# A change to a kernel

A Trainium2 kernel in Tile for eight cores. Each change is traced through the code before it is run; then its result is given, and at the end why.

## The inputs

From the reference program:

~~~python
kernel_name = 'mk_prb_d1_jaxref_r8_1775c2'
~~~

The reference program's inputs, by name, type and shape, before any split over the cores:

~~~text
L0_attn_hidden_states: bfloat16 [8, 256, 128]
L0_attn_Wq: bfloat16 [128, 128]
L0_attn_Wf: bfloat16 [128, 128]
L0_attn_Wi: bfloat16 [128, 128]
L0_attn_g_weight: bfloat16 [128]
L0_attn_Wo: bfloat16 [128, 128]
L0_ffn_centroids: bfloat16 [8, 128]
L0_ffn_Wp: bfloat16 [128, 128]
L0_ffn_bp: bfloat16 [128]
L0_ffn_W1: bfloat16 [8, 128, 512]
L0_ffn_b1: bfloat16 [8, 512]
L0_ffn_W2: bfloat16 [8, 512, 128]
L0_ffn_b2: bfloat16 [8, 128]
~~~

## The kernel

This version passes the check below.

~~~python
import concourse.bass as bass
import concourse.tile as tile
from concourse import mybir
from concourse.libnrt import (
    PhysicalAddress,
    get_dma_mask_from_physical,
    logical_to_physical_core_id,
)
F32 = mybir.dt.float32
F16 = mybir.dt.float16
BF16 = mybir.dt.bfloat16
U32 = mybir.dt.uint32
ALU = mybir.AluOpType
ACT = mybir.ActivationFunctionType
ENG = mybir.EngineType
H = 8
DK = 16
D = 128
T = 256
E = 8
F = 512
PE_BIAS = (0, 1, 2)
NTOK = 12
def input_shard_spec():
    return {"L0_attn_hidden_states": (("core_a", "core_b", "hbm"), None, None)}
def kernel(tc: tile.TileContext, ins: dict, outs: list) -> None:
    nc = tc.nc
    out = outs[0]
    x_d = ins["L0_attn_hidden_states"]
    V, S, P, PE, SP = nc.vector, nc.scalar, nc.gpsimd, nc.tensor, nc.sync
    with (
        tc.sbuf_pool(name="const", bufs=1) as cp,
        tc.sbuf_pool(name="work", bufs=1) as wp,
        tc.psum_pool(name="ph", bufs=2) as php,
        tc.psum_pool(name="py", bufs=2) as pyp,
        tc.psum_pool(name="pd", bufs=3) as pdp,
        tc.psum_pool(name="po", bufs=1) as pop,
        tc.manual_schedule(engines={ENG.PE, ENG.Activation, ENG.DVE, ENG.Pool, ENG.SP}),
    ):
        x = cp.tile([128, 2, D], BF16, name="x")
        wf = cp.tile([D, D], BF16, name="wf")
        wq = cp.tile([D, D], BF16, name="wq")
        wi = cp.tile([D, D], BF16, name="wi")
        wo = cp.tile([D, D], BF16, name="wo")
        wpj = cp.tile([D, D], BF16, name="wpj")
        gw = cp.tile([D, 1], BF16, name="gw")
        bp = cp.tile([D, 1], BF16, name="bp")
        cen = cp.tile([128, D], BF16, name="cen")
        b1r = cp.tile([128, F], BF16, name="b1r")
        otk = cp.tile([128, 2, H, DK], BF16, name="otk")
        b1c = cp.tile([128, E, 4], BF16, name="b1c")
        b2 = cp.tile([128, 2, D], BF16, name="b2")
        w1 = cp.tile([D, E, F], BF16, name="w1")
        w2 = cp.tile([128, E, 4, D], BF16, name="w2")
        land = cp.tile([128, 8, 2 * D], BF16, name="land")
        onesf = cp.tile([128, 128], F32, name="onesf")
        onesb = cp.tile([128, 1], BF16, name="onesb")
        identf = cp.tile([128, 128], F32, name="identf")
        identb = cp.tile([128, 128], BF16, name="identb")
        iden16 = cp.tile([128, 128], F16, name="iden16")
        bo = cp.tile([128, H], BF16, name="bo")
        bow = cp.tile([128, H, DK], BF16, name="bow")
        zb = cp.tile([128, 144], BF16, name="zb")
        pwn = cp.tile([128, 2], F32, name="pwn")
        pwh = cp.tile([128, 4], F32, name="pwh")
        epst = cp.tile([128, 1], F32, name="epst")
        iot = cp.tile([128, E], U32, name="iot")
        xT = cp.tile([D, T + 1], F16, name="xT")
        dx = cp.tile([D, T], F16, name="dx")
        wie = cp.tile([D, DK, H, DK], BF16, name="wie")
        dum = cp.tile([128, 512], BF16, name="dum")
        scr = cp.tile([128, 2], F32, name="scr")
        combp = wp.tile([128, 128], F32, name="combp")
        w1v = ins["L0_ffn_W1"].rearrange("e d f -> d e f")
        w2v = ins["L0_ffn_W2"].rearrange("e (p j) d -> p e j d", j=4)
        SP.dma_start(out=x[:], in_=x_d[0].rearrange("(p i) d -> p i d", i=2))
        V.memset(cen[:].bitcast(U32), 0)
        S.dma_start(out=cen[0:E, :], in_=ins["L0_ffn_centroids"][:, :])
        SP.dma_start(out=wi[:], in_=ins["L0_attn_Wi"][:, :])
        S.dma_start(out=wf[:], in_=ins["L0_attn_Wf"][:, :])
        V.memset(dum[:].bitcast(U32), 0)
        V.memset(epst[:], 1e-5)
        V.memset(xT[:, 0:1], 0.0)
        V.memset(b1r[:].bitcast(U32), 0)
        V.memset(land[:].bitcast(F32), 0.0)
        V.memset(onesb[:], 1.0)
        SP.dma_start(out=wpj[:], in_=ins["L0_ffn_Wp"][:, :])
        SP.dma_start(out=wq[:], in_=ins["L0_attn_Wq"][:, :])
        SP.dma_start(out=bp[:], in_=ins["L0_ffn_bp"][:].rearrange("(p o) -> p o", o=1))
        SP.dma_start(out=w1[:, 0:1], in_=w1v[:, 0:1])
        SP.dma_start(out=b1r[0:E, :], in_=ins["L0_ffn_b1"][:, :])
        SP.dma_start(out=w2[:, 0:1], in_=w2v[:, 0:1])
        SP.dma_start(out=b1c[:], in_=ins["L0_ffn_b1"].rearrange("e (p j) -> p e j", j=4))
        SP.dma_start(out=w1[:, 1:3], in_=w1v[:, 1:3])
        SP.dma_start(out=w2[:, 1:3], in_=w2v[:, 1:3])
        SP.dma_start(out=w1[:, 3:5], in_=w1v[:, 3:5])
        SP.dma_start(out=w2[:, 3:5], in_=w2v[:, 3:5])
        SP.dma_start(out=gw[:], in_=ins["L0_attn_g_weight"][:].rearrange("(p o) -> p o", o=1))
        SP.dma_start(out=w1[:, 5:8], in_=w1v[:, 5:8])
        SP.dma_start(out=wo[:], in_=ins["L0_attn_Wo"][:, :])
        SP.dma_start(out=w2[:, 5:8], in_=w2v[:, 5:8])
        P.memset(onesf[:], 1.0)
        P.affine_select(out=identf[:], in_=onesf[:], pattern=[[-1, 128]], compare_op=ALU.is_equal,
                        fill=0.0, base=0, channel_multiplier=1)
        P.tensor_copy(iden16[:], identf[:])
        P.tensor_copy(identb[:], identf[:])
        P.memset(pwn[:], -0.5)
        P.memset(pwh[:], 0.5)
        P.memset(zb[:], 0.0)
        P.memset(bo[:], 0.125)
        P.affine_select(out=bo[:], in_=bo[:], pattern=[[-DK, H]], compare_op=ALU.is_ge,
                        fill=0.0, base=0, channel_multiplier=1)
        P.affine_select(out=bo[:], in_=bo[:], pattern=[[DK, H]], compare_op=ALU.is_ge,
                        fill=0.0, base=DK - 1, channel_multiplier=-1)
        P.iota(iot[:], pattern=[[1, E]], base=0, channel_multiplier=0)
        P.memset(b2[:].bitcast(U32), 0)
        P.memset(combp[:], 0.0)
        P.memset(otk[:], 0.0)
        for i in range(2):
            SP.dma_start(out=b2[8 * i : 8 * i + 8, i], in_=ins["L0_ffn_b2"][:, :])
        S.activation(scr[:, 0:1], epst[:], ACT.Sqrt)
        warm = php.tile([128, 512], F32, name="warm", tag="h")
        for _ in range(8):
            PE.matmul(warm[:], lhsT=dum[:, 0:128], rhs=dum[:], start=True, stop=True)
        cj = wp.tile([128, D], F16, name="cj")
        cs = wp.tile([128, 1], F32, name="cs")
        cm_ = wp.tile([128, 1], F32, name="cm_")
        ci = wp.tile([128, 1], F32, name="ci")
        csq = wp.tile([128, D], BF16, name="csq")
        wiv = wi[:].rearrange("d (h j) -> d j h", j=DK)
        def widen(c, eng):
            dst = wie[:, 4 * c : 4 * c + 4]
            src = wiv[:, 4 * c : 4 * c + 4].unsqueeze(3).to_broadcast([D, 4, H, DK])
            eng.tensor_copy(dst, src)
        st = wp.tile([128, 2, 6], F32, name="st")
        mv = wp.tile([128, 2, 2], F32, name="mv")
        for i in range(2):
            V.bn_stats(out=st[:, i], in_=x[:, i])
        for i in range(2):
            V.bn_aggr(out=mv[:, i], in_=st[:, i])
        V.scalar_tensor_tensor(csq[:], in0=cen[:], scalar=1.0, in1=cen[:], op0=ALU.mult, op1=ALU.mult,
                               accum_out=cs[:])
        P.tensor_scalar(cm_[:], cs[:], 1e-14, None, op0=ALU.max)
        P.tensor_tensor(ci[:], cm_[:], pwn[:, 0:1], op=ALU.pow)
        P.tensor_scalar(ci[:], ci[:], 0.95, 1.0, op0=ALU.mult, op1=ALU.min)
        widen(0, P)
        P.tensor_scalar(cj[:], cen[:], ci[:], None, op0=ALU.mult)
        widen(1, P)
        P.tensor_copy(zb[:, 15:143:DK], bo[:])
        P.tensor_copy(bow[:], bo[:].unsqueeze(2).to_broadcast([128, H, DK]))
        widen(2, P)
        widen(3, P)
        sd = wp.tile([128, 2], F32, name="sd")
        rstd = wp.tile([128, 2], F32, name="rstd")
        S.activation(sd[:], mv[:, :, 1], ACT.Sqrt, bias=epst[:])
        S.activation(scr[:, 1:2], epst[:], ACT.Gelu)
        V.reciprocal(rstd[:], sd[:])
        xn = wp.tile([128, 2, D], F16, name="xn")
        for i in range(2):
            V.tensor_scalar(xn[:, i], x[:, i], mv[:, i, 0:1], rstd[:, i : i + 1],
                            op0=ALU.subtract, op1=ALU.mult)
        xtp = [pop.tile([D, 128], F16, name="xtp0", tag="o"), pyp.tile([D, 128], F16, name="xtp1", tag="y")]
        for i in range(2):
            PE.transpose(xtp[i][:], xn[:, i], iden16[:])
        rps = pdp.tile([128, 3, 16], F32, name="rps", tag="d")
        PE.matmul(rps[:, 2, 0:8], lhsT=cs[:].to_broadcast([128, 128]), rhs=identf[:, 0:8], start=True, stop=True)
        xTt = xT[:, 1 : T + 1]
        V.tensor_copy(xT[:, 1 : T + 1 : 2], xtp[0][:])
        S.activation(xT[:, 2 : T + 1 : 2], xtp[1][:], ACT.Copy)
        fps = pdp.tile([128, T], F32, name="fps", tag="d")
        PE.matmul(fps[:], lhsT=wf[:], rhs=xTt, start=True, stop=True)
        V.tensor_tensor(dx[:], xT[:, 0:T], xTt, op=ALU.subtract)
        xp = pyp.tile([D, T], F32, name="xp", tag="y")
        PE.matmul(xp[:], lhsT=wpj[:], rhs=xTt, start=True, stop=True)
        qps = pyp.tile([128, T], F32, name="qps", tag="y")
        PE.matmul(qps[:], lhsT=wq[:], rhs=xTt, start=True, stop=True)
        tf = wp.tile([128, T], F32, name="tf")
        a = wp.tile([128, T], F32, name="a")
        tq = wp.tile([128, T], F32, name="tq")
        q = wp.tile([128, T], BF16, name="q")
        bpf = wp.tile([D, 1], F32, name="bpf")
        xps = wp.tile([D, T], F16, name="xps")
        xpq = wp.tile([D, T], BF16, name="xpq")
        dtiles = {}
        def dpair(j2):
            dps = pdp.tile([128, 2, T], F32, name="dps", tag="d")
            for jj in range(2):
                PE.matmul(dps[:, jj], lhsT=wie[:, 2 * j2 + jj].rearrange("d h k -> d (h k)"), rhs=dx[:],
                          start=True, stop=True)
            dtiles[j2] = dps
        us = wp.tile([128, DK, T], BF16, name="us")
        qus = wp.tile([128, DK, T], BF16, name="qus")
        def scan(j):
            V.tensor_tensor_scan(us[:, j], dtiles[j // 2][:, j % 2], a[:], 0.0, op0=ALU.add, op1=ALU.mult)
        def qmul(j, eng, n=1):
            if n == 1:
                eng.tensor_tensor(qus[:, j], us[:, j], q[:], op=ALU.mult)
            else:
                eng.tensor_tensor(qus[:, j : j + n], us[:, j : j + n],
                                  q[:].unsqueeze(1).to_broadcast([128, n, T]), op=ALU.mult)
        hps_of = {}
        hs = wp.tile([128, 2 * E, 2, T], BF16, name="hs")
        def mm1(n):
            e, h2 = divmod(n, 2)
            hps = php.tile([128, 2, T], F32, name="hps", tag="h")
            for k in range(2):
                j = 2 * h2 + k
                if e in PE_BIAS:
                    PE.matmul(hps[:, k], lhsT=b1r[:, j::4], rhs=identb[:, e : e + 1].to_broadcast([128, T]),
                              start=True, stop=False)
                PE.matmul(hps[:, k], lhsT=w1[:, e, j::4], rhs=xTt, start=e not in PE_BIAS, stop=True)
            hps_of[n] = hps
        def gelu(n):
            e, h2 = divmod(n, 2)
            if e in PE_BIAS:
                S.activation(hs[:, n], hps_of[n][:], ACT.Gelu)
            else:
                for k in range(2):
                    S.activation(hs[:, n, k], hps_of[n][:, k], ACT.Gelu,
                                 bias=b1f[:, e, 2 * h2 + k : 2 * h2 + k + 1])
        yps = {}
        def mm2(n):
            e, h2 = divmod(n, 2)
            g = e // 2
            if n % 4 == 0:
                yps[g] = pyp.tile([128, 2, 2, D], F32, name="yps", tag="y")
            for i in range(2):
                for k in range(2):
                    PE.matmul(yps[g][:, e % 2, i], lhsT=hs[:, n, k, i::2], rhs=w2[:, e, 2 * h2 + k],
                              start=(n % 4 == 0 and i == 0 and k == 0),
                              stop=(n % 4 == 3 and i == 1 and k == 1), skip_group_check=True)
        def red(j):
            if j < NTOK:
                for i in range(2):
                    PE.matmul(otok[:, i, :, j], lhsT=qus[:, j, i::2], rhs=bo[:], start=True, stop=True)
            else:
                PE.matmul(ops, lhsT=zb[:, 15 - j : 143 - j], rhs=qus[:, j], start=False, stop=(j == DK - 1),
                          skip_group_check=True)
        yc = wp.tile([128, E // 2, 2, 2, D], BF16, name="yc")
        def combine(g, eng):
            if eng is S:
                for e2 in range(2):
                    for i in range(2):
                        S.activation(yc[:, g, e2, i], yps[g][:, e2, i], ACT.Copy,
                                     scale=comb[:, i, 2 * g + e2 : 2 * g + e2 + 1])
            else:
                eng.tensor_tensor(yc[:, g], yps[g][:],
                                  comb[:, :, 2 * g : 2 * g + 2].rearrange("p i e -> p e i").unsqueeze(3)
                                  .to_broadcast([128, 2, 2, D]), op=ALU.mult)
        def gather(g):
            for e2 in range(2):
                PE.matmul(rest_ps, lhsT=identb[:],
                          rhs=yc[:, g, e2].rearrange("p i d -> p (i d)"), start=False,
                          stop=(g == 3 and e2 == 1), skip_group_check=True)
        rt = wp.tile([128, 2, 9], F32, name="rt")
        ss = wp.tile([128, 2], F32, name="ss")
        sm = wp.tile([128, 2], F32, name="sm")
        xn2 = wp.tile([128, 2], F32, name="xn2")
        omx = wp.tile([128, 2], F32, name="omx")
        cn2 = wp.tile([128, E], F32, name="cn2")
        omc = wp.tile([128, E], F32, name="omc")
        base = wp.tile([128, 2, E], F32, name="base")
        df = wp.tile([128, 2, E], F32, name="df")
        dn = wp.tile([128, 2, E], F32, name="dn")
        na = wp.tile([128, 2, E], F32, name="na")
        mx = wp.tile([128, 2, 8], F32, name="mx")
        mi = wp.tile([128, 2, 8], U32, name="mi")
        ar = wp.tile([128, 2, 2], F32, name="ar")
        zm = wp.tile([128, 2, 2], F32, name="zm")
        z = wp.tile([128, 2, 2], F32, name="z")
        rc = wp.tile([128, 2], F32, name="rc")
        tw = wp.tile([128, 2, 2], F32, name="tw")
        cm = wp.tile([128, 2, 2, E], F32, name="cm")
        comb = combp[:, 0:16].rearrange("p (i e) -> p i e", i=2)
        cT = wp.tile([D, E], F16, name="cT")
        b1f = wp.tile([128, E, 4], F32, name="b1f")
        gwf = wp.tile([D, 1], F32, name="gwf")
        wog = wp.tile([D, D], BF16, name="wog")
        qv = wp.tile([128, T], BF16, name="qv")
        S.activation(bpf[:], bp[:], ACT.Copy)
        S.activation(tf[:], fps[:], ACT.Tanh, scale=0.5)
        S.activation(xps[:], xp[:], ACT.Identity, bias=bpf[:])
        S.activation(xpq[:], xp[:], ACT.Square, bias=bpf[:])
        V.tensor_scalar(cn2[:], rps[:, 2, 0:8], 0.9025, None, op0=ALU.min)
        V.tensor_scalar(omc[:], rps[:, 2, 0:8], 0.9025, 1.0, op0=ALU.min, op1=ALU.subtract)
        V.tensor_scalar(a[:], tf[:], 0.5, 0.5, op0=ALU.mult, op1=ALU.add)
        dpair(0)
        mm1(0)
        ctp = pdp.tile([D, 128], F16, name="ctp", tag="d")
        PE.transpose(ctp[:], cj[:], iden16[:])
        S.activation(cT[:], ctp[:, 0:E], ACT.Copy)
        S.activation(tq[:], qps[:], ACT.Tanh, scale=0.5)
        for i in range(2):
            PE.matmul(rps[:, i, 0:1], lhsT=xpq[:, i::2], rhs=onesb[:], start=True, stop=True)
        for i in range(2):
            PE.matmul(rps[:, i, 1:9], lhsT=xps[:, i::2], rhs=cT[:], start=True, stop=True)
        mm1(1)
        dpair(1)
        scan(0)
        gelu(0)
        V.tensor_scalar(ss[:], rps[:, 0:2, 0], 1e-14, None, op0=ALU.max)
        V.tensor_scalar(xn2[:], rps[:, 0:2, 0], 0.9025, None, op0=ALU.min)
        V.tensor_copy(rt[:, :, 0:8], rps[:, 0:2, 1:9])
        P.tensor_tensor(sm[:], ss[:], pwn[:], op=ALU.pow)
        P.tensor_scalar(sm[:], sm[:], -1.9, -2.0, op0=ALU.mult, op1=ALU.max)
        P.tensor_tensor(df[:], rt[:, :, 0:8], sm[:].unsqueeze(2).to_broadcast([128, 2, E]), op=ALU.mult)
        scan(1)
        gelu(1)
        V.scalar_tensor_tensor(dn[:], in0=xn2[:].unsqueeze(2).to_broadcast([128, 2, E]), scalar=1.0,
                               in1=omc[:].unsqueeze(1).to_broadcast([128, 2, E]), op0=ALU.subtract, op1=ALU.mult)
        V.tensor_tensor(base[:], xn2[:].unsqueeze(2).to_broadcast([128, 2, E]),
                        cn2[:].unsqueeze(1).to_broadcast([128, 2, E]), op=ALU.add)
        V.tensor_scalar(dn[:], dn[:], 1e-7, None, op0=ALU.add)
        V.scalar_tensor_tensor(q[:], in0=tq[:], scalar=1.0, in1=qps[:], op0=ALU.add, op1=ALU.mult)
        V.reciprocal(dn[:], dn[:])
        P.tensor_tensor(df[:], df[:], base[:], op=ALU.add)
        P.tensor_tensor(df[:], df[:], dn[:], op=ALU.mult)
        P.tensor_scalar(na[:], df[:], 5e-8, -2.0, op0=ALU.max, op1=ALU.mult)
        mm1(2)
        scan(2)
        gelu(2)
        dpair(2)
        mm1(3)
        mm2(0)
        vq = pop.tile([128, 2, T], F32, name="vq", tag="o")
        PE.matmul(vq[:, 0], lhsT=wi[:], rhs=xTt, start=True, stop=True)
        PE.matmul(vq[:, 1], lhsT=bow[:].rearrange("p h k -> p (h k)"), rhs=q[:], start=True, stop=True)
        vsb = wp.tile([128, T], F32, name="vsb")
        P.tensor_copy(b1f[:], b1c[:])
        qmul(0, P)
        scan(3)
        for i in range(2):
            V.max(out=mx[:, i], in_=na[:, i])
        V.scalar_tensor_tensor(zm[:], in0=mx[:, :, 0:2], scalar=-2.0, in1=mx[:, :, 0:2], op0=ALU.add, op1=ALU.mult)
        P.tensor_scalar(ar[:], mx[:, :, 0:2], -1.0, 1.0, op0=ALU.mult, op1=ALU.add)
        P.tensor_tensor(z[:], zm[:], pwh[:].rearrange("p (a b) -> p a b", a=2), op=ALU.pow)
        gelu(3)
        S.activation(vsb[:], vq[:, 0], ACT.Copy)
        mm1(4)
        mm2(1)
        scan(4)
        V.tensor_tensor(qv[:], vq[:, 1], vsb[:], op=ALU.mult)
        otok = pop.tile([128, 2, H, DK], F32, name="otok", tag="o")
        P.tensor_tensor(z[:], z[:], ar[:], op=ALU.add)
        gelu(4)
        dpair(3)
        mm1(5)
        mm2(2)
        scan(5)
        V.reciprocal(rc[:], z[:, :, 1])
        V.max_index(out=mi[:, 0], in_max=mx[:, 0], in_values=na[:, 0])
        V.tensor_tensor(rc[:], rc[:], z[:, :, 0], op=ALU.mult)
        V.max_index(out=mi[:, 1], in_max=mx[:, 1], in_values=na[:, 1])
        V.tensor_scalar(tw[:, :, 0], rc[:], 1.0, None, op0=ALU.add)
        V.tensor_tensor(cm[:], iot[:].unsqueeze(1).unsqueeze(1).to_broadcast([128, 2, 2, E]),
                        mi[:, :, 0:2].unsqueeze(3).to_broadcast([128, 2, 2, E]), op=ALU.is_equal)
        V.reciprocal(tw[:, :, 0], tw[:, :, 0])
        P.tensor_copy(gwf[:], gw[:])
        gelu(5)
        mm1(6)
        mm2(3)
        scan(6)
        V.tensor_tensor(tw[:, :, 1], rc[:], tw[:, :, 0], op=ALU.mult)
        gelu(6)
        for j in range(1, 7):
            qmul(j, P)
        dpair(4)
        mm1(7)
        mm2(4)
        red(0)
        scan(7)
        V.tensor_tensor(cm[:], cm[:], tw[:].unsqueeze(3).to_broadcast([128, 2, 2, E]), op=ALU.mult)
        qmul(7, P)
        gelu(7)
        mm1(8)
        mm2(5)
        scan(8)
        V.tensor_tensor(comb, cm[:, :, 0], cm[:, :, 1], op=ALU.add)
        qmul(8, P)
        gelu(8)
        combine(0, S)
        dpair(5)
        mm1(9)
        mm2(6)
        red(1)
        scan(9)
        qmul(9, P)
        gelu(9)
        mm1(10)
        mm2(7)
        red(2)
        scan(10)
        qmul(10, P)
        gelu(10)
        dpair(6)
        mm1(11)
        red(3)
        mm2(8)
        scan(11)
        combine(1, V)
        qmul(11, P)
        gelu(11)
        S.activation(wog[:], wo[:], ACT.Copy, scale=gwf[:])
        mm1(12)
        mm2(9)
        red(4)
        scan(12)
        qmul(12, P)
        gelu(12)
        dpair(7)
        mm1(13)
        mm2(10)
        red(5)
        rest_t = pdp.tile([128, T], F32, name="rest_ps", tag="d")
        rest_ps = rest_t[:]
        PE.matmul(rest_ps, lhsT=identb[:], rhs=x[:].rearrange("p i d -> p (i d)"),
                  start=True, stop=False, skip_group_check=True)
        gather(0)
        scan(13)
        gelu(13)
        mm1(14)
        mm2(11)
        red(6)
        gather(1)
        scan(14)
        gelu(14)
        qmul(13, V, 2)
        mm1(15)
        red(7)
        mm2(12)
        red(8)
        gelu(15)
        mm2(13)
        cbp = php.tile([128, 128], F32, name="cbp", tag="h")
        PE.transpose(cbp[:], combp[:], identf[:])
        cbT = wp.tile([128, 128], BF16, name="cbT")
        S.activation(cbT[:], cbp[:], ACT.Copy)
        mm2(14)
        red(9)
        mm2(15)
        red(10)
        red(11)
        combine(2, S)
        scan(15)
        qmul(15, V)
        S.activation(otk[:, :, :, 0:NTOK], otok[:, :, :, 0:NTOK], ACT.Copy)
        S.activation(scr[:, 0:1], epst[:], ACT.Sqrt)
        ops_t = pdp.tile([128, T], F32, name="ops", tag="d")
        ops = ops_t[:]
        PE.matmul(ops, lhsT=identb[:], rhs=qv[:], start=True, stop=False, skip_group_check=True)
        for j in range(NTOK, DK - 1):
            red(j)
        for i in range(2):
            PE.matmul(ops[:, i::2], lhsT=otk[:, i].rearrange("p h j -> p (h j)"), rhs=identb[:],
                      start=False, stop=False, skip_group_check=True)
        red(15)
        for i in range(2):
            PE.matmul(rest_ps[:, 128 * i : 128 * i + 128], lhsT=cbT[:], rhs=b2[:, i], start=False, stop=False,
                      skip_group_check=True)
        gather(2)
        combine(3, V)
        osb = wp.tile([128, T], BF16, name="osb")
        osq = wp.tile([128, T], BF16, name="osq")
        V.tensor_copy(osb[:], ops)
        S.activation(osq[:], ops, ACT.Square)
        os2 = php.tile([128, 2], F32, name="os2", tag="h")
        for i in range(2):
            PE.matmul(os2[:, i : i + 1], lhsT=osq[:, i::2], rhs=onesb[:], start=True, stop=True)
        rs = wp.tile([128, 2], F32, name="rs")
        S.activation(rs[:], os2[:], ACT.Sqrt, scale=1.0 / D, bias=epst[:])
        aps = pdp.tile([128, 2, D], F32, name="aps", tag="d")
        for i in range(2):
            PE.matmul(aps[:, i], lhsT=osb[:, i::2], rhs=wog[:], start=True, stop=True)
        gather(3)
        V.reciprocal(rs[:], rs[:])
        att = wp.tile([128, 2, D], F32, name="att")
        for i in range(2):
            S.activation(att[:, i], aps[:, i], ACT.Copy, scale=rs[:, i : i + 1])
        mine = wp.tile([128, 2, D], BF16, name="mine")
        for i in range(2):
            V.tensor_tensor(mine[:, i], rest_ps[:, D * i : D * i + D], att[:, i], op=ALU.add)
        outv = out.rearrange("r (p i) d -> p r (i d)", i=2)
        mine_f = mine[:].rearrange("p i d -> p (i d)")
        SP.dma_start(out=outv[:, 0], in_=mine_f)
        with tc.collective(replica_groups=[list(range(8))], shared_outs=[land[:]], sems=1) as cc:
            for arm in tc.SwitchCoreId([mybir.EngineType.Pool]):
                rank = arm.logical % 8
                base = arm.logical - rank
                root = logical_to_physical_core_id(base, arm.node_id_4, trn_type="TRN2")
                phys = int(arm) % 128
                if rank == 0:
                    total = 0
                    for r in range(1, 8):
                        src = logical_to_physical_core_id(base + r, arm.node_id_4, trn_type="TRN2")
                        total += bin(get_dma_mask_from_physical(src, root)).count("1")
                    cc.wait_entry_barrier(synchronizes=[land[:]])
                    cc.wait_inc(cc.sems[0], total, acquire=[land[:]])
                else:
                    pa = PhysicalAddress.from_phys(root, node_id=arm.node_id_4)
                    cc.remote_dma(land[:, rank, :], mine_f, remote_sem=cc.sems[0], pid=pa.pnc,
                                  routing_id=pa.rid, dma_engine_mask=get_dma_mask_from_physical(phys, root))
        SP.dma_start(out=outv[:, 1:8], in_=land[:, 1:8])
~~~

## The check

Each version is built for the chip and then run in the instruction-level simulator with its race detector on. The run must end, and the outputs must be finite and agree with the reference within bounds. A version can fail by a data race, a semaphore race, a deadlock, NaN or inf, wrong values, a read of memory that it has not written, or a refusal by the build. The simulator fills memory that was never written with NaN and refuses most reads of bytes that still belong to an earlier tile. Tile gives a tile its slot at its first write; tiles of one tag take their slots in the order in which the code first writes them, while other ready work may be reordered; a deadlock over slots is found when the kernel is built. The race detector takes semaphore waits and drains, with what follows from them, as order. Queue order serves between TensorE's matmuls and transposes, except in the row-tile case below; on another engine it does not order a compute instruction's write after an earlier compute instruction's read, whatever the distance. It also counts as data races, when nothing orders them, two engines on one PSUM bank and 32-partition quadrant, reads included; two matmuls from different row tiles of one tiling mode into one bank and quadrant; and two Pool instructions in which different Q7 cores both read or both write the same 16 partitions, the cores being counted from each operand's start partition. A wait on an engine's compute instruction covers its earlier compute instructions. Most reads of SBUF or PSUM bytes last written under another tensor's name are refused, padding included.

## Change 1, to the kernel above

~~~diff
--- before.py
+++ after.py
@@ -19,7 +19,7 @@
 T = 256
 E = 8
 F = 512
-PE_BIAS = (0, 1, 2)
+PE_BIAS = (0,)
 NTOK = 12
 def input_shard_spec():
     return {"L0_attn_hidden_states": (("core_a", "core_b", "hbm"), None, None)}
@@ -237,16 +237,17 @@
                 PE.matmul(ops, lhsT=zb[:, 15 - j : 143 - j], rhs=qus[:, j], start=False, stop=(j == DK - 1),
                           skip_group_check=True)
         yc = wp.tile([128, E // 2, 2, 2, D], BF16, name="yc")
-        def combine(g, eng):
+        def combine(g, eng, e2s=(0, 1)):
             if eng is S:
-                for e2 in range(2):
+                for e2 in e2s:
                     for i in range(2):
                         S.activation(yc[:, g, e2, i], yps[g][:, e2, i], ACT.Copy,
                                      scale=comb[:, i, 2 * g + e2 : 2 * g + e2 + 1])
             else:
-                eng.tensor_tensor(yc[:, g], yps[g][:],
-                                  comb[:, :, 2 * g : 2 * g + 2].rearrange("p i e -> p e i").unsqueeze(3)
-                                  .to_broadcast([128, 2, 2, D]), op=ALU.mult)
+                lo, n = e2s[0], len(e2s)
+                eng.tensor_tensor(yc[:, g, lo : lo + n], yps[g][:, lo : lo + n],
+                                  comb[:, :, 2 * g + lo : 2 * g + lo + n].rearrange("p i e -> p e i").unsqueeze(3)
+                                  .to_broadcast([128, n, 2, D]), op=ALU.mult)
         def gather(g):
             for e2 in range(2):
                 PE.matmul(rest_ps, lhsT=identb[:],
@@ -378,7 +379,6 @@
         V.tensor_tensor(comb, cm[:, :, 0], cm[:, :, 1], op=ALU.add)
         qmul(8, P)
         gelu(8)
-        combine(0, S)
         dpair(5)
         mm1(9)
         mm2(6)
@@ -392,6 +392,7 @@
         scan(10)
         qmul(10, P)
         gelu(10)
+        combine(0, S)
         dpair(6)
         mm1(11)
         red(3)
@@ -426,43 +427,41 @@
         gelu(14)
         qmul(13, V, 2)
         mm1(15)
-        red(7)
+        for j in range(7, NTOK):
+            red(j)
+        S.activation(otk[:, :, :, 0:NTOK], otok[:, :, :, 0:NTOK], ACT.Copy)
         mm2(12)
-        red(8)
         gelu(15)
-        mm2(13)
         cbp = php.tile([128, 128], F32, name="cbp", tag="h")
         PE.transpose(cbp[:], combp[:], identf[:])
         cbT = wp.tile([128, 128], BF16, name="cbT")
         S.activation(cbT[:], cbp[:], ACT.Copy)
-        mm2(14)
-        red(9)
-        mm2(15)
-        red(10)
-        red(11)
-        combine(2, S)
-        scan(15)
-        qmul(15, V)
-        S.activation(otk[:, :, :, 0:NTOK], otok[:, :, :, 0:NTOK], ACT.Copy)
         S.activation(scr[:, 0:1], epst[:], ACT.Sqrt)
         ops_t = pdp.tile([128, T], F32, name="ops", tag="d")
         ops = ops_t[:]
         PE.matmul(ops, lhsT=identb[:], rhs=qv[:], start=True, stop=False, skip_group_check=True)
+        mm2(13)
+        mm2(14)
+        for i in range(2):
+            PE.matmul(ops[:, i::2], lhsT=otk[:, i].rearrange("p h j -> p (h j)"), rhs=identb[:],
+                      start=False, stop=False, skip_group_check=True)
         for j in range(NTOK, DK - 1):
             red(j)
-        for i in range(2):
-            PE.matmul(ops[:, i::2], lhsT=otk[:, i].rearrange("p h j -> p (h j)"), rhs=identb[:],
-                      start=False, stop=False, skip_group_check=True)
+        scan(15)
+        qmul(15, V)
+        mm2(15)
         red(15)
         for i in range(2):
             PE.matmul(rest_ps[:, 128 * i : 128 * i + 128], lhsT=cbT[:], rhs=b2[:, i], start=False, stop=False,
                       skip_group_check=True)
+        combine(2, V)
         gather(2)
-        combine(3, V)
         osb = wp.tile([128, T], BF16, name="osb")
         osq = wp.tile([128, T], BF16, name="osq")
         V.tensor_copy(osb[:], ops)
         S.activation(osq[:], ops, ACT.Square)
+        combine(3, S, e2s=(0,))
+        combine(3, V, e2s=(1,))
         os2 = php.tile([128, 2], F32, name="os2", tag="h")
         for i in range(2):
             PE.matmul(os2[:, i : i + 1], lhsT=osq[:, i::2], rhs=onesb[:], start=True, stop=True)
~~~

### Trace

1. The diff in order.
   - `PE_BIAS` shrinks to `(0,)`, so e = 1 and 2 change path in `mm1` (PE, tag h) and `gelu` (Activation, reads `b1f`).
   - `combine` gains `e2s`, so the vector form slices `yc`, `yps[g]` and `comb`.
   - `combine(0, S)` moves from after `gelu(8)` to after `gelu(10)` (tag y).
   - In the tail, `red(7)` to `red(11)` are grouped, the `otk` copy moves up, `mm2(13)` to `mm2(15)` are respaced, and the first `ops` matmul (tag d) comes earlier.
   - The `otk` matmuls now precede `red(12)` to `red(14)`, and `scan(15)` and `qmul(15, V)` follow them.
   - `combine(2, ...)` goes to V, and `combine(3, ...)` is split between S and V.

2. `PE_BIAS`, PE side. `if e in PE_BIAS:` guards the bias matmul, and the main one has `start=e not in PE_BIAS, stop=True`.
   - n = 0 (e = 0): a bias matmul with start, then an accumulating one, for k = 0 and 1.
   - n = 2 (e = 1): one matmul per k, with start True. hps is [128, 2, 256] fp32, or 2048 bytes, which is one bank. The k = 1 start clears the bits of the whole bank, but k = 0 is already complete and only bits are cleared, not data, as the Trainium skill's PSUM page states. The values stay.
   - n = 15 (e = 7): unchanged.

   The PE side holds.

3. `PE_BIAS`, Activation side. For e not in `PE_BIAS`, `gelu` uses `bias=b1f[:, e, 2 * h2 + k : 2 * h2 + k + 1]`. Before the change, the first such call was n = 6 (e = 3). Now it is n = 2 (e = 1, h2 = 0), reading `b1f[:, 1, 0:1]` and `b1f[:, 1, 1:2]`. Who writes those bytes?
   - `b1f = wp.tile([128, E, 4], F32, name="b1f")` only names the tile.
   - The one writer is `P.tensor_copy(b1f[:], b1c[:])`. The DMA fills `b1c`, a different bf16 tile.

   Is that copy traced before `gelu(2)`? The printed order is `mm1(2)`, `scan(2)`, `gelu(2)`, `dpair(2)`, `mm1(3)`, `mm2(0)`, the two `vq` matmuls, `vsb = wp.tile(...)`, then `P.tensor_copy(b1f[:], b1c[:])`. The copy comes after `gelu(2)`.

   Dependencies follow the traced order of accesses, so `gelu(2)` has no earlier write to wait for. The later copy is at most ordered after that read. Since a tile gets its slot at its first write, `b1f` has none yet when `gelu(2)` names it. No hunk moves the copy, and no other line writes `b1f`. `gelu(3)` (n = 3) and `gelu(4)` (e = 2) come after the copy and are sound. `gelu(2)` reads memory that has not been written, on every schedule.

4. `combine` slices. For e2s = (0, 1), lo = 0 and n = 2, giving the old shapes. For `combine(3, V, e2s=(1,))`, lo = 1 and n = 1: out `yc[:, 3, 1:2]` is [128, 1, 2, 128], the input `yps[3][:, 1:2]` has the same shape, and `comb[:, :, 7:8]` rearranged and broadcast is [128, 1, 2, 128]. One tensor input is in PSUM and `comb` is in SBUF, which is legal on VectorE. `combine(3, S, e2s=(0,))` fills `yc[:, 3, 0]`. Together they cover both halves that `gather(3)` reads.

   S and V read one bank of `yps[3]` (2 × 2 × 128 × 4 = 2048 bytes). The PSUM page counts a ScalarE read with a VectorE read as a collision, but same-bank accesses by two engines inside one tile are serialized by the dependency tracker. This closes.

5. Tag y with `combine(0, S)` later. Slot order is xtp1, xp, qps, yps0, yps1, yps2, yps3 over two slots. yps2 is first written by `mm2(8)` and needs `combine(0)` or `combine(1, V)` done. Activation runs `gelu(10)`, `combine(0)`, then `gelu(11)`. `gelu(10)` needs `mm1(10)`, which PE issues before `mm2(8)`. `combine(0)` needs `mm2(3)` and `comb`, both earlier. Does `mm1(11)`, ahead of `mm2(8)` on PE, need anything past `combine(0)`? It needs `gelu(9)` only. No cycle. yps3 at `mm2(12)` needs `combine(1, V)`, which is issued after `scan(11)` and is unaffected.

6. Tag d, three slots: dps5, dps6, dps7, rest_ps, ops, aps. `ops` takes the slot of dps6, freed by `scan(13)`, which precedes `scan(14)` on V. dps7 is still live for `scan(15)`, in its own slot. `aps` takes that slot after `scan(15)`, which waits for no later PE instruction. No cycle.

7. Tag h: `cbp` follows hps14 and hps15 and needs `gelu(14)`. `os2` needs `gelu(15)`. On Activation the `otk` copy now precedes `gelu(15)`; it waits for `red(11)`, which waits for `qmul(11, P)`. Neither depends on `gelu(15)`. PE's `mm2(14)` and `mm2(15)` read hs 14 and 15, both made from earlier work. Closed.

8. The `ops` group. The identity matmul with start comes first, then the two `otk` matmuls, `red(12)` to `red(14)`, and last `red(15)` with stop. Only one start falls in that bank, so the sum is reordered but complete. `red(13)` and `red(14)` need `qmul(13, V, 2)`, issued earlier on V. `red(15)` needs `qmul(15, V)`, which waits on `scan(15)` alone. `otk[:, :, :, 12:16]` keeps the zeros of `P.memset(otk[:], 0.0)`.

9. Late combines. `combine(2, V)` precedes `gather(2)` in the trace and reads yps2, complete after `mm2(11)`. `combine(3, ...)` follows `mm2(15)` and precedes `gather(3)`. Both orders are sound.

10. Weighing. The reordering in the tail, the split `combine` and the slot rotation all close. The `PE_BIAS` change moves the first use of `b1f` from `gelu(6)` to `gelu(2)`, ahead of the only line that fills it. That fault does not depend on timing and comes early. The forecast is a read of memory that was never written; NaN would be its consequence if the read went through.

Verdict before the run: it reads memory that it has not written, or goes out of bounds (chance of passing: 3 in 100).

### Result

The version read memory that it had not written, or went out of bounds.

~~~text
concourse.bass_interp.WorkerFailure: Worker process crashed during simulation: 1 (exit code 1), 2 (exit code 1), 3 (exit code 1), 4 (exit code 1), 5 (exit code 1), 6 (exit code 1), 7 (exit code 1), 8 (exit code 1)
Worker 1 raised RuntimeError: Attempt to read data for sbuf tensor b1f_276 (id: 80) accessed memory that's uninitialized
(The other workers' errors are in this exception's `raised`, and on stderr.)
~~~

## Trying a fix

Step 3 found this fault: `b1f_276` in worker 1's error is the tile `b1f`, which `gelu(2)` reads as bias ahead of its only writer. The repair traces `P.tensor_copy(b1f[:], b1c[:])` before `mm1(2)`; `PE_BIAS = (0,)` stays.

~~~diff
--- before.py
+++ after.py
@@ -318,4 +318,5 @@
         P.tensor_tensor(df[:], df[:], dn[:], op=ALU.mult)
         P.tensor_scalar(na[:], df[:], 5e-8, -2.0, op0=ALU.max, op1=ALU.mult)
+        P.tensor_copy(b1f[:], b1c[:])
         mm1(2)
         scan(2)
@@ -328,5 +329,4 @@
         PE.matmul(vq[:, 1], lhsT=bow[:].rearrange("p h k -> p (h k)"), rhs=q[:], start=True, stop=True)
         vsb = wp.tile([128, T], F32, name="vsb")
-        P.tensor_copy(b1f[:], b1c[:])
         qmul(0, P)
         scan(3)
~~~

The copy fills all 32 columns of `b1f` before `gelu(2)` is traced, so that activation waits for it. The copy needs the `b1c` DMA and its place behind `na` on Pool; that chain needs `V.reciprocal(dn[:], dn[:])`, traced before `scan(2)`, and nothing from `gelu(2)`, so no cycle appears. No tile grows. The remaining risk is a second fault in the reordered tail, which the early stop may have hidden; its slots and orders close. Chance of passing: 90 in 100.

The patched version passed the check.

The run confirms that the fault is cured, with every value within bounds; the patched version was not run on a chip. No line of the change is given up. Pool's own order stays the same, because only other engines' work stood between `na` and the copy. `gelu(2)` gives up its overlap with Pool's chain up to `na`. Directly after `widen(3, P)` would also do, without that wait, but only if the line `b1f = wp.tile([128, E, 4], F32, name="b1f")`, which stands below that place, is moved up ahead of the copy (not run).

## Why change 1 failed

The rule is a write before the first read, in the order in which the code makes its accesses; it comes from the check, which refuses most reads of memory that was never written, a bias such as this one included. Before the change the tuple `(0, 1, 2)` protected these lines: the first reader of `b1f` was then `gelu(6)`, long after the copy.

A chip would be harmed too: the code gives `gelu(2)` no bias to wait for, so it would add whatever those bytes held to expert 1's hidden values (not run).

The trace in hindsight. Step 3 decided it, and the message confirms the tensor.

Step 6 stands up to a recount. dps6 holds j = 12 and 13, and dps7 holds j = 14 and 15. In the code's order `rest_ps` and dps7 are still live when `ops` is first written, so `ops` counts on the slot of dps6, freed by `scan(13)`. `scan(15)` frees that of dps7 before `aps` is written.

The failing version reached the simulator, so the build had found no deadlock over slots, as steps 5 to 7 expected. Its run stopped too early to test the values and orders of steps 2, 4, 8 and 9. The patched version keeps those lines and passed, which agrees with these steps.

To carry over. When a flag tuple moves loop indices to another branch, find the first index that now takes it and check that every tile the branch reads, here a bias copy, is written earlier in the code.
